# Placement of the per-group message pre-activation add within the vector engine's one-hot quad building in the fast path

A Trainium2 kernel in raw Bass, reviewed for correctness before it was run.

## The reference

~~~python
import numpy as np
import jax
import jax.numpy as jnp
def _softmax(x, axis=-1):
    return jax.nn.softmax(x, axis=axis)
def _gelu(x):
    return jax.nn.gelu(x, approximate=True)
def _silu(x):
    return jax.nn.silu(x)
def _sigmoid(x):
    return jax.nn.sigmoid(x)
def _layernorm(x, axis=-1, eps=1e-05):
    m = jnp.mean(x, axis=axis, keepdims=True)
    v = jnp.var(x, axis=axis, keepdims=True)
    return (x - m) / jnp.sqrt(v + eps)
def _scatter_add(tgt, idx, src, axis=0):
    return tgt.at[idx].add(src)
def _segment_sum(src, seg, n):
    return jax.ops.segment_sum(src, seg, n)
kernel_name = 'mk_gnn_preln_d2_gnn_r8_89a80f'
def setup_inputs(seed: int=0):
    np.random.seed(seed)
    _w = jnp.asarray
    def _rec_inputs():
        import jax
        import jax.numpy as jnp
        _gk = jax.random.key(seed)
        x = -0.0005121 + 1.001 * jax.random.normal(jax.random.fold_in(_gk, 1), (6250, 64), jnp.float32)
        _s = jax.random.randint(jax.random.fold_in(_gk, 2), (100000,), 0, 6250, jnp.int32)
        _d = jax.random.randint(jax.random.fold_in(_gk, 3), (100000,), 0, 6250, jnp.int32)
        _loop = jnp.arange(6250, dtype=jnp.int32)
        src = jnp.concatenate([_s, _d, _loop])
        dst = jnp.concatenate([_d, _s, _loop])
        _o = jnp.argsort(dst, stable=True)
        src = src[_o]
        dst = dst[_o]
        edge_attr_64 = 0.000189758 + 1.00013 * jax.random.normal(jax.random.fold_in(_gk, 11), (206250, 64), jnp.float32)
        edge_weight = jax.random.uniform(jax.random.fold_in(_gk, 13), (206250,), jnp.float32, 0.0, 0.999998)
        return (x, src, dst, edge_attr_64, edge_weight)
    x, src, dst, edge_attr_64, edge_weight = _rec_inputs()
    def _L0_gnn_setup():
        import jax, jax.numpy as jnp
        import numpy as np
        N, E = (6250, 100000)
        NODE_D, EDGE_D, HID = (64, 64, 64)
        key = jax.random.key(seed)
        ks = jax.random.split(key, 12)
        node_features = jax.random.normal(ks[0], (N, NODE_D), dtype=jnp.float32)
        edge_index = jax.random.randint(ks[1], (2, E), 0, N, dtype=jnp.int64)
        edge_features = jax.random.normal(ks[2], (E, EDGE_D), dtype=jnp.float32)
        s = 0.05
        W1 = jax.random.normal(ks[3], (NODE_D + EDGE_D, HID), dtype=jnp.float32) * s
        b1 = jax.random.normal(ks[4], (HID,), dtype=jnp.float32) * s
        W2 = jax.random.normal(ks[5], (HID, HID), dtype=jnp.float32) * s
        b2 = jax.random.normal(ks[6], (HID,), dtype=jnp.float32) * s
        U1 = jax.random.normal(ks[7], (NODE_D + HID, HID), dtype=jnp.float32) * s
        c1 = jax.random.normal(ks[8], (HID,), dtype=jnp.float32) * s
        U2 = jax.random.normal(ks[9], (HID, NODE_D), dtype=jnp.float32) * s
        c2 = jax.random.normal(ks[10], (NODE_D,), dtype=jnp.float32) * s
        return {'node_features': node_features, 'edge_index': edge_index, 'edge_features': edge_features, 'W1': W1, 'b1': b1, 'W2': W2, 'b2': b2, 'U1': U1, 'c1': c1, 'U2': U2, 'c2': c2}
    _L0_gnn_all = _L0_gnn_setup()
    _L0_gnn_in = {k: v for k, v in _L0_gnn_all.items() if k in ('W1', 'b1', 'W2', 'b2', 'U1', 'c1', 'U2', 'c2')}
    del _L0_gnn_all
    def _L1_gnn_setup():
        import jax, jax.numpy as jnp
        import numpy as np
        N_NODES = 6250
        N_EDGES = 100000
        D_FEAT = 64
        key = jax.random.key(seed)
        k1, k2, k3 = jax.random.split(key, 3)
        x = jax.random.normal(k1, (N_NODES, D_FEAT), dtype=jnp.float32)
        eidx = jax.random.randint(k2, (2, N_EDGES), 0, N_NODES, dtype=jnp.int64)
        enorm = jax.random.uniform(k3, (N_EDGES,), dtype=jnp.float32)
        return {'x': x, 'eidx': eidx, 'enorm': enorm}
    _L1_gnn_all = _L1_gnn_setup()
    _L1_gnn_in = {k: v for k, v in _L1_gnn_all.items() if k in ()}
    del _L1_gnn_all
    return {'x': x, 'src': src, 'dst': dst, 'edge_attr_64': edge_attr_64, 'edge_weight': edge_weight, 'L0_gnn_W1': _L0_gnn_in['W1'], 'L0_gnn_b1': _L0_gnn_in['b1'], 'L0_gnn_W2': _L0_gnn_in['W2'], 'L0_gnn_b2': _L0_gnn_in['b2'], 'L0_gnn_U1': _L0_gnn_in['U1'], 'L0_gnn_c1': _L0_gnn_in['c1'], 'L0_gnn_U2': _L0_gnn_in['U2'], 'L0_gnn_c2': _L0_gnn_in['c2']}
def reference(x, src, dst, edge_attr_64, edge_weight, L0_gnn_W1, L0_gnn_b1, L0_gnn_W2, L0_gnn_b2, L0_gnn_U1, L0_gnn_c1, L0_gnn_U2, L0_gnn_c2):
    import jax
    import jax.numpy as jnp
    def _L0_gnn_ref(node_features, edge_index, edge_features, W1, b1, W2, b2, U1, c1, U2, c2):
        import jax, jax.numpy as jnp
        import numpy as np
        N, E = (6250, 100000)
        NODE_D, EDGE_D, HID = (64, 64, 64)
        src = edge_index[0]
        dst = edge_index[1]
        src_features = node_features[src]
        msg_input = jnp.concatenate([src_features, edge_features], axis=-1)
        h = jax.nn.relu(msg_input @ W1 + b1)
        messages = h @ W2 + b2
        aggregated = jax.ops.segment_sum(messages, dst, num_segments=node_features.shape[0])
        update_input = jnp.concatenate([node_features, aggregated], axis=-1)
        g = jax.nn.relu(update_input @ U1 + c1)
        new_node_features = g @ U2 + c2
        return new_node_features
    def _L1_gnn_ref(x, eidx, enorm):
        import jax, jax.numpy as jnp
        import numpy as np
        N_NODES = 6250
        N_EDGES = 100000
        D_FEAT = 64
        sidx, tidx = (eidx[0], eidx[1])
        message = x[sidx] * enorm[:, None]
        res = jax.ops.segment_sum(message, tidx, num_segments=x.shape[0])
        return res
    edge_index = jnp.stack([src, dst])
    h = jnp.maximum(_layernorm(x, axis=-1), 0.0)
    x = x + _L0_gnn_ref(h, edge_index, edge_attr_64, L0_gnn_W1, L0_gnn_b1, L0_gnn_W2, L0_gnn_b2, L0_gnn_U1, L0_gnn_c1, L0_gnn_U2, L0_gnn_c2)
    h = jnp.maximum(_layernorm(x, axis=-1), 0.0)
    x = x + _L1_gnn_ref(h, edge_index, edge_weight)
    return x
_drawn_inputs = setup_inputs
def setup_inputs(seed=0):
    import zlib
    import numpy as np
    out = dict(_drawn_inputs(seed))
    spreads = {}
    factors = {'edge_attr_64': 3.034, 'L0_gnn_c1': 4.032, 'L0_gnn_b1': 2.75}
    for name, (base, spread) in spreads.items():
        noise = np.random.default_rng([zlib.crc32(name.encode()), seed]).standard_normal(out[name].shape)
        drawn = base * np.exp(spread * noise) if base else spread * noise
        out[name] = jnp.asarray(drawn.astype(out[name].dtype))
    for name, factor in factors.items():
        out[name] = (out[name] * factor).astype(out[name].dtype)
    return out
~~~

## The kernel before

This version passed the check below.

Parts that the change does not touch are left out, as marked.

~~~python
from contextlib import ExitStack
import concourse.bass as bass
from concourse import mybir
ALU = mybir.AluOpType
ACT = mybir.ActivationFunctionType
F32 = mybir.dt.float32
I32 = mybir.dt.int32
BF16 = mybir.dt.bfloat16
F16 = mybir.dt.float16
AX_X = mybir.AxisListType.X
ds = bass.ds
P = 128
D = 64
T = 8
GE = P * T
W = 40
RING = 3
TWO = 2
NP = 125
BLK = 5
CN = NP * BLK
BC = BLK * D
WT = 6
PARTS = 3
DEG = 96
FAR = -20000.0
ROUND = 12582912.0
SLACK = 31.0
WB = 112
STAGE = 4
QUAD = 4
LATE = 2
BACK = 6
SPLIT = 3
PIECES = 10
SLOTS = 4
ALONE = 6
ENGINES_SHARE = (slice(0, 112), slice(112, NP))
RAW = 4
IN_H2 = 6
EARLY = 19
BOTH = 6
LEAD = 9
def steps(eng, count, unroll, body):
# ... lines 45 to 47 left out
    with eng.Fori(1, count // unroll) as turn:
        for slot in range(unroll):
            body(turn * unroll + slot, slot)
def piped(eng, count, unroll, stages, between=None, alone=None):
    assert count % unroll == 0
    longest = max(lag for lag, _ in stages)
# ... lines 54 to 74 left out
def in_turns(eng, count, unroll, stages, alone):
    longest = max(lag for lag, _ in stages)
    whole = count // unroll
    assert alone % unroll == 0 and alone >= longest
    def step(c, s):
        for lag, body in stages:
# ... lines 81 to 95 left out
def build(nc, x, src, dst, edge_attr, edge_weight, w1, b1, w2, b2, u1, c1, u2, c2, out):
    N = x.shape[0]
    E = src.shape[0]
    NB = N // NP
    CHUNKS = NB // BLK
    FULL = E // GE
    GROUPS = FULL + 1
    OVERLAP = FULL * GE - (E - GE)
    HALF = (GROUPS // 2 + 1, GROUPS // 2 - 1)
    BATCHES = GROUPS // 2
    TILES = GROUPS * T
    COLS = 2 * T * WT
    GC = T * WT
    ROW = NB * GC
    KEYS = NB * WT
    PARAMETERS = 11
    BADS = 2 * T + 6
    WINDOWS = -(-N // W)
    assert GROUPS % 2 == 0 and HALF[0] % 2 == 0 and max(HALF) <= P and KEYS <= 512
    assert N == NB * NP and NB == CHUNKS * BLK and CHUNKS % 2 == 0 and FULL % RING == 0
    per_group = N * GE / E
    SUMMED = [min(GROUPS, -int(-(CN * (c + 1) + SLACK) // per_group) + 1) for c in range(CHUNKS)]
    READY = [SUMMED[c] + 6 for c in range(CHUNKS)]
    QUADS = GROUPS // QUAD
    GAP = 4
# ... lines 121 to 124 left out
    LATE_AT, LATE_STEP, LATE_FRONT = {}, [], []
# ... lines 126 to 128 left out
    for s in range(GROUPS):
# ... lines 130 to 132 left out
        until = min([at for at in READY if at > s] + [GROUPS])
        due = sum(READY[c] <= s and QUAD * q + QUAD + 3 <= s for c, q in waiting)
        upto = 3 if due > 2 * sum(not updating(i) for i in range(s, until)) else 2
        if len(waiting) > 1 and s < GROUPS - 2 and waiting[0][0] == waiting[1][0] and \
                s < max(READY[waiting[1][0]], QUAD * waiting[1][1] + QUAD + 3):
            continue
        while waiting and len(LATE_AT[s]) < upto:
            c, q = waiting[0]
            if s < max(READY[c], QUAD * q + QUAD + 3):
# ... lines 142 to 144 left out
            assert not late_of[q] or LATE_STEP[late_of[q][-1]] + 3 <= s
            LATE_FRONT.append(late_of[q][-1] if late_of[q] else None)
            late_of[q].append(n)
            LATE_STEP.append(s)
            LATE_AT[s].append((n, c, q))
    LATE_QUAD = [q for s in range(GROUPS) for _, _, q in LATE_AT[s]]
    def late_joined(s, first, upto):
        return upto - first == 2 and LATE_AT[s][first][1] == LATE_AT[s][first + 1][1]
    def late_place(s, i):
        many = len(LATE_AT[s])
        first = 1 if many == 3 else 0
        if i >= first and late_joined(s, first, many):
            return LATE_AT[s][i][0] % LATE
        return max(i - first, 0)
# ... lines 159 to 164 left out
    ENDS = QUADS + 1
    FINAL = CHUNKS - 1
    AHEAD = 4
    assert SUMMED[FINAL] == GROUPS and SUMMED[FINAL - 1] + GAP + 2 <= GROUPS and ready_for(BATCHES - 1)
    assert AHEAD <= SLOTS and AHEAD <= PIECES // 2
    def groups_of(q):
        return min(QUAD, GROUPS - QUAD * q)
# ... lines 172 to 175 left out
    FIRST_PIECE = [sum(len(chunks_left(i)) for i in range(q)) for q in range(ENDS + 1)]
    def has_body(b):
        return ready_for(b) < CHUNKS - 1
    STEP = int(per_group)
    def window(b):
        return 2 * STEP * (b - 1)
    SHIFT = WB - 2 * STEP
    LAST_BATCH = [max(b for b in range(BATCHES) if b == 0 or window(b) < CN * (c + 1)) for c in range(CHUNKS)]
    assert all(window(b) + WB <= N + W for b in range(BATCHES))
    table1 = nc.dram_tensor("table1", (N, D), F32, kind="Internal").ap()
    table2 = nc.dram_tensor("table2", (N, D), F32, kind="Internal").ap()
    adjacency = nc.dram_tensor("adjacency", (GROUPS, P, ROW), F32, kind="Internal").ap()
    partial = nc.dram_tensor("partial", (P, BATCHES * COLS), F32, kind="Internal").ap()
    QCOLS = QUAD * GC
    CW = BLK * GC
    tail = nc.dram_tensor("tail", (ENDS, P, QUAD * CW), F32, kind="Internal").ap()
    assert all(multiplied(b) > 0 for b in range(BATCHES))
    with ExitStack() as ctx:
        def sb(name, shape, dt=F32):
            return ctx.enter_context(nc.sbuf_tensor(name, shape, dt))
        def psum(name, shape):
            return ctx.enter_context(nc.psum_tensor(name, shape, F32))
        def sem(name):
            return ctx.enter_context(nc.semaphore(name))
# ... lines 200 to 266 left out
        QW = 2 * P
        KW = 2 * KEYS
        bld = sb("bld", [P, 2 * (QW + PARTS * QW + KW)])
        bld_bf = bld[:, :].bitcast(BF16)
        assert 2 * GROUPS * T <= 2 * (QW + PARTS * QW + KW) and PIECES * 4 * BLK * GC <= STAGE * ROW
        def quad(at, n):
            return bld_bf[:, 2 * at:2 * at + 4 * n].rearrange("p (e t) -> p e t", t=4)
# ... lines 274 to 295 left out
        ROWS = T * D
        HELD = 2 * CN
        HELD_END = HELD + (EARLY - RAW - IN_H2) * ROWS
        assert RAW * ROWS <= LATE * QUAD * CW + 2 * QCOLS and IN_H2 * ROWS <= NB * D and ROWS <= 2 * BC
        assert HELD_END <= N + W - WB and EARLY > RAW + IN_H2 >= BOTH > RAW and BOTH % RING == 0
        def flat_rows(g):
            if g < RAW:
                return late_all[:, g * ROWS:(g + 1) * ROWS]
            if g < RAW + IN_H2:
                return h2_all[:, (g - RAW) * ROWS:(g - RAW + 1) * ROWS]
            at = N + HELD + (g - RAW - IN_H2) * ROWS
            return nodes[:, at:at + ROWS]
        def rows_of(g):
# ... lines 309 to 342 left out
        build_pair = [pair[2], pair[3]]
        assert max(SPLIT * NP, BC, 2 * QCOLS) <= 2 * QCOLS and 2 * QCOLS + 2 * W <= 512
        final_g = [pair[2][:, 0, :], pair[2][:, 1, :]]
        final_up = pair[2][:, 0, :]
# ... lines 347 to 349 left out
        RAW_DVE = ("summed", "mean", "cent", "var", "rstd", "made")
        RAW_ACT = ("sq", "std", "kept")
# ... lines 352 to 480 left out
        def edge_row(place):
            return E - GE if isinstance(place, int) and place == 0 else (place - 1) * GE
        def first_of(h):
            return h * HALF[0]
# ... lines 485 to 492 left out
        def back_loads(n):
            return sum(LATE_FRONT[i] is not None or ready_for(2 * LATE_QUAD[i]) > 0
                       for i in range(n % BACK, n + 1, BACK))
        def half_of(bank, i):
# ... lines 497 to 513 left out
        def _(sp):
# ... lines 515 to 554 left out
            def load_late(n, c, q, fresh):
                if n == 0:
                    sp.wait_ge(pre_made, RAW)
                if fresh:
                    for half in range(STAGE // 2):
# ... lines 560 to 564 left out
                front = LATE_FRONT[n]
                if front is not None:
                    sp.wait_ge(late_stored[front % BACK], 16 * (front // BACK + 1))
                elif ready_for(2 * q):
                    for b in (2 * q, 2 * q + 1):
                        i = direct_upto(b)
                        sp.wait_ge(s_stored[i % 2], 16 * ((i + 1) // 2))
                if front is not None or ready_for(2 * q):
                    if n >= BACK:
                        sp.wait_ge(late_stored[n % BACK], 16 * (n // BACK))
# ... lines 575 to 580 left out
            def load_partial(q):
                wait_count(sp, u_kept, q - SLOTS + 1)
                if q < QUADS and late_of[q]:
                    n = late_of[q][-1]
                    sp.wait_ge(late_stored[n % BACK], 16 * (n // BACK + 1))
# ... lines 586 to 603 left out
            def fast_groups():
                for g in range(SLOTS):
                    load_ea(g, g % TWO)
                for s in range(GROUPS):
                    if s % 2 == 0 and 2 <= s <= GROUPS:
                        store_adjacency(s // 2 - 1)
                    if s % 2 == 0 and s >= 4:
                        b = s // 2 - 2
                        if b < BATCHES and ready_for(b):
                            store_partial(b)
                    for n, c, q in LATE_AT.get(s - 1, []):
# ... lines 615 to 664 left out
        def _(pool):
# ... lines 666 to 689 left out
            def gather(table, g, to):
                for t in range(T):
                    pool.indirect_dma_start(
                        out=to[:, t, :], out_offset=None, in_=table,
                        in_offset=bass.IndirectOffsetOnAxis(ap=idx[:, g, t:t + 1], axis=0),
                    ).then_inc(gathered[g % RING], 16)
            def landed(g):
                wait_count(pool, gathered[g % RING], (g // RING + 1) * 16 * T)
            def fast_gather(g):
                if g >= EARLY + RING:
                    pool.wait_ge(pre_made, g - RING + 1)
                elif g >= RING:
                    landed(g - RING)
                    if g >= LEAD:
                        pool.wait_ge(pre_made, g - LEAD + 1)
                gather(x if g < RAW else table1, g, rows_of(g))
            def gather1(g):
                if g >= RING:
# ... lines 708 to 713 left out
            pool.wait_ge(idx_loaded, 32)
            for g in range(RAW):
                fast_gather(g)
            pool.wait_ge(kept_act, 4)
            for s in range(2):
                pool.wait_ge(t1_stored[s], 16 * CHUNKS)
            for g in range(RAW, BOTH):
                fast_gather(g)
            pool.wait_ge(fast_made, 2)
# ... lines 723 to 738 left out
        def _(act):
# ... lines 740 to 750 left out
            act.dma_start(idx[:, 0, :], src[E - GE:E].rearrange("(p t) -> p t", t=T)).then_inc(idx_loaded, 16)
            act.dma_start(idx[:, 1:RAW, :], src[0:(RAW - 1) * GE].rearrange("(g p t) -> p g t", p=P, t=T)
                          ).then_inc(idx_loaded, 16)
            act.dma_start(w1a[0:D, :], w1[0:D, :]).then_inc(w1_loaded, 16)
# ... lines 755 to 780 left out
            def keep_sources():
                for j in range(4):
                    keep(j, idx, RAW if j < 2 else 0)
            def clear(first, last, cleared):
                act.activation(sums1[:, first:last], ones[:, 0:1].to_broadcast([P, last - first]), ACT.Copy,
# ... lines 786 to 827 left out
            def keep_tiles(g, j):
                i = g * (T // 2) + j
                if j == 0 and g % 2 == 0 and g >= STAGE:
                    half, pairs = g // 2 % (STAGE // 2), range(g // 2 % (STAGE // 2), g // 2, STAGE // 2)
                    wait_count(act, adj_stored[half], 16 * sum(has_body(b) for b in pairs))
# ... lines 833 to 865 left out
            def fast_groups():
# ... lines 867 to 871 left out
                for s in range(GROUPS):
                    if s < GROUPS:
                        for j in range(2):
                            keep_tiles(s, j)
                        make_hid_fast(s, s % TWO)
                        if s + 1 < RAW:
                            square_raw(s + 1)
                        for j in range(2, T // 2):
                            keep_tiles(s, j)
                            if s + 1 < RAW and j == 2:
                                root_raw(s + 1)
                        if s + 1 < RAW:
                            keep_raw(s + 1)
                        if s == EARLY + 1:
# ... lines 886 to 888 left out
                        if s + 2 < GROUPS:
                            keep_turned_ea(s + 2, s % TWO)
                    if s % 2 == 1 and s >= 3:
                        b = (s - 3) // 2
                        if b < BATCHES and ready_for(b):
                            keep_partial(b)
                    for c in range(CHUNKS):
# ... lines 896 to 951 left out
        def _(pe):
# ... lines 953 to 1108 left out
            def late_products(s, first, upto):
                joined = late_joined(s, first, upto)
                for i in range(first, upto, 2 if joined else 1):
                    n, c, q = LATE_AT[s][i]
                    if i == first:
                        wait_count(pe, late_kept, n)
                        wait_count(pe, x1_made, sum(SUMMED[k] < s for k in range(CHUNKS)))
                        wait_count(pe, acc_added, s if len(LATE_AT[s]) == 3 and first == 0 else s + 1)
                    pe.wait_ge(h2_staged, c + 1)
                    pe.wait_ge(late_loaded[n % LATE], 16 * (n // LATE + 1))
# ... lines 1119 to 1168 left out
            def fast_groups():
# ... lines 1170 to 1174 left out
                for s in range(GROUPS):
                    if s < GROUPS:
                        for t in range(4):
                            build_tile(s, t)
                        if RAW <= s + 1 < GROUPS:
                            pe.wait_ge(pre_made, s + 1)
                            make_q(s + 1, (s + 1) % TWO, q_bank)
# ... lines 1182 to 1188 left out
                        sum_hid(s, s % TWO)
                        if s + 1 < RAW:
                            turn_raw(s + 1)
                            pe.wait_ge(pre_made, s + 1)
                            make_raw_q(s + 1, (s + 1) % TWO, q_bank)
                    b = s // 2 - 1
                    if 0 <= b < BATCHES and ready_for(b):
                        direct(b, s % 2)
                    if s == GROUPS - 1:
# ... lines 1198 to 1210 left out
            def multiply(q):
                bank, many = end_bank[q % 2], groups_of(q)
                wait_count(pe, u_kept, q - 1)
                for i, c in enumerate(chunks_left(q)):
# ... lines 1215 to 1219 left out
                    held = piece[0:NP, slot, 0:many * CW].rearrange("p (g h c) -> p g h c", g=many, c=GC)
                    odd = c == CHUNKS - 1 and len(chunks_left(q)) % 2
                    for h in range(BLK - odd):
                        k = c * BLK + h
                        last = pe.matmul(half_of(bank, i + h)[:, 0:many * GC], h2[:, k * D:(k + 1) * D], held[:, :, h, :],
                                         start=(i == 0 and h < 2), stop=(not odd and k >= NB - 2))
                    if odd:
                        of = many // 2
# ... lines 1228 to 1320 left out
        def _(dve):
            def centre(n):
                def body(c, slot):
# ... lines 1324 to 1326 left out
                    wait_step(dve, ln_sum, k)
                    dve.tensor_scalar(of_chunk(mean, c), of_chunk(row_sum, c), 1.0 / D, None,
                                      ALU.mult).then_inc(ln_mean, 1)
                    wait_step(dve, ln_mean, k)
# ... lines 1331 to 1381 left out
            for h in range(2):
                dve.tensor_scalar(t_off[:, h, :], t_base[:, h, :], base[:, h:h + 1], None,
                                  ALU.subtract).then_inc(t_off_made, 1)
            dve.wait_ge(lowest_set, 2)
# ... lines 1386 to 1388 left out
            dve.wait_ge(t_range_made, 4)
            dve.tensor_scalar(t_bad[:, :, :], t_min[:, :, :], 0.0, None, ALU.is_lt).then_inc(t_bad_made, 1)
            dve.wait_ge(t_off_made, 2)
            dve.tensor_tensor(t_end[:, :, :], t_off[:, :, :], t_max[:, :, :], ALU.add).then_inc(t_off_made, 1)
# ... lines 1393 to 1396 left out
            for h in range(2):
                n = HALF[h]
                dve.tensor_scalar(t_pos[:, h, :], t_off[:, h, :], delta[:, h:h + 1], None,
                                  ALU.add).then_inc(t_pos_made, 1)
                dve.tensor_scalar(bad[0:n, 2 * T + 2 + h:2 * T + 3 + h], delta[0:n, h:h + 1], -0.5, None,
                                  ALU.is_lt).then_inc(bad_made, 1)
                dve.tensor_scalar(bad[0:n, 2 * T + 4 + h:2 * T + 5 + h], delta[0:n, h:h + 1], WB - W + 0.5, None,
                                  ALU.is_gt).then_inc(bad_made, 1)
            for h in range(2):
# ... lines 1406 to 1430 left out
            for h in range(2):
                n = HALF[h]
                dve.wait_ge(hi_made, h + 1)
                dve.tensor_scalar(hi_g[0:n, h, :], hi_g[0:n, h, :], ROUND, None, ALU.add).then_inc(hi_made, 1)
            for h in range(2):
                n = HALF[h]
                dve.wait_ge(hi_made, h + 3)
                dve.tensor_scalar(hi_g[0:n, h, :], hi_g[0:n, h, :], -ROUND, None, ALU.add).then_inc(hi_made, 1)
            for h in range(2):
                n = HALF[h]
# ... lines 1441 to 1462 left out
            dve.wait_ge(bad_counted, 1)
            dve.tensor_scalar(fast_f[:, :], bad_all[:, :], 0.5, None, ALU.is_lt).then_inc(fast_made, 1)
            dve.wait_ge(fast_made, 1)
            dve.tensor_copy(fast_i[:, :], fast_f[:, :]).then_inc(fast_made, 1)
            dve.tensor_scalar(base[:, :], base[:, :], fast_f[:, :], None, ALU.mult).then_inc(base_set, 1)
            dve.tensor_tensor(twice[:, :], ident[:, 0:D], ident[:, D:P], ALU.add).then_inc(twice_made, 1)
            dve.wait_ge(base_set, 1)
            for h in range(2):
                n = HALF[h]
                dve.tensor_scalar(rel_g[0:n, h, :], dst_i[0:n, h, :], base[0:n, h:h + 1], None,
                                  ALU.subtract).then_inc(rel_masked if h else rel_made, 1)
                if h == 0:
# ... lines 1475 to 1479 left out
            dve.tensor_tensor(w_left, wgt, part[0][:, :, :], ALU.subtract).then_inc(w_split, 1)
            dve.wait_ge(w_split, 2)
            dve.tensor_copy(part[1][:, :, :], w_left).then_inc(w_split, 1)
            dve.wait_ge(w_split, 3)
            dve.tensor_tensor(w_left, w_left, part[1][:, :, :], ALU.subtract).then_inc(w_split, 1)
            dve.wait_ge(w_split, 4)
            dve.tensor_copy(part[2][:, :, :], w_left).then_inc(w_split, 1)
            dve.wait_ge(base_made, 1)
            dve.wait_ge(kept_act, 20)
            dve.wait_ge(w_split, 5)
            dve.wait_ge(consts_set, 9)
            dve.wait_ge(sums_cleared, 3)
            fast = dve.value_load(fast_i[0:1, 0:1], min_val=0, max_val=1)
            iota_bc = iota[:, 0:W].rearrange("p (o w) -> p o w", o=1).to_broadcast([P, T, W])
            def over_window(ap):
                return ap.rearrange("p (t o) -> p t o", o=1).to_broadcast([P, T, W])
            def over(ap, n):
                return ap.rearrange("p (o t) -> p o t", o=1).to_broadcast([P, n, 4])
            def at_group(table, g):
                return table[:, g, :] if isinstance(g, int) else table[:, ds(g, 1), :].rearrange("p o t -> p (o t)")
            def add_product(g, place, bank):
                slot = place % TWO
                gathered_wait(dve, g, place % RING, BOTH)
                wait_step(dve, q_made, g)
                wait_step(dve, hid_made, g - TWO)
                dve.tensor_tensor(pre[:, slot, :, :], rows[:, place % RING, :, :],
                                  bank.rearrange("p (t f) -> p t f", f=D), ALU.add).then_inc(pre_made, 1)
            def add_fast(g):
                slot = g % TWO
                if g >= RAW:
                    gathered_wait(dve, g, g % RING, 0)
                else:
                    dve.wait_ge(q_made, g + 1)
                of = q_bank.rearrange("p (t f) -> p t f", f=D)
                if g < RAW:
                    dve.tensor_copy(pre[:, slot, :, :], of).then_inc(pre_made, 1)
                else:
                    dve.tensor_tensor(pre[:, slot, :, :], rows_of(g), of, ALU.add).then_inc(pre_made, 1)
            def centre_raw(g):
                of = rows_of(g)
                gathered_wait(dve, g, g % RING, 0)
                dve.tensor_reduce(e_sum[:, :], of, AX_X, ALU.add).then_inc(raw_dve, 1)
                dve.wait_ge(raw_dve, after_raw(RAW_DVE, "summed", g))
                dve.tensor_scalar(e_mean[:, :], e_sum[:, :], 1.0 / D, None, ALU.mult).then_inc(raw_dve, 1)
                dve.wait_ge(raw_dve, after_raw(RAW_DVE, "mean", g))
                dve.tensor_tensor(of, of, spread(e_mean[:, :], D), ALU.subtract).then_inc(raw_dve, 1)
            def variance_raw(g):
                dve.wait_ge(raw_act, after_raw(RAW_ACT, "sq", g))
                dve.tensor_reduce(e_var[:, :], sq_all[:, 0:ROWS].rearrange("p (t f) -> p t f", f=D), AX_X,
                                  ALU.add).then_inc(raw_dve, 1)
            def normalise_raw(g):
                of = rows_of(g)
                dve.wait_ge(raw_act, after_raw(RAW_ACT, "std", g))
                dve.reciprocal(e_rstd[:, :], e_std[:, :]).then_inc(raw_dve, 1)
                dve.wait_ge(raw_dve, after_raw(RAW_DVE, "rstd", g))
                dve.scalar_tensor_tensor(out=of, in0=of, scalar=0.0, in1=spread(e_rstd[:, :], D), op0=ALU.max,
                                         op1=ALU.mult).then_inc(raw_dve, 1)
            def make_hot(g):
                dve.tensor_tensor(hot[:, g % TWO, :, :], iota_bc, over_window(rel[:, g, :]),
                                  ALU.is_equal).then_inc(hot_made, 1)
            def add_sums(g):
                start = dve.value_load(base_row[0:1, g:g + 1], min_val=0, max_val=N)
                to, count = sums1[:, ds(start, W)], nodes[DEG:DEG + 1, ds(start, W)]
                wait_step(dve, group_done, g)
                wait_step(dve, acc_added, g - 1)
                dve.tensor_tensor(to, to, sum_bank[:, 0:W], ALU.add)
                dve.tensor_tensor(count, count, sum_bank[DEG:DEG + 1, W:2 * W], ALU.add).then_inc(acc_added, 1)
            def sum_hot(g):
                wait_step(dve, hot_made, g)
                dve.tensor_reduce(hot_sum[:, g % TWO, :], hot[:, g % TWO, :, :].rearrange("p t w -> p w t"), AX_X,
                                  ALU.add).then_inc(hot_summed, 1)
            def make_quad(q, take=None):
                g, t = q // 2, q % 2 * 4
                def keys_of(u):
                    return dve.tensor_scalar(hot_key[q % 2][:, u, :], iota_key[:, :], key[:, g, t + u:t + u + 1], None,
                                             ALU.is_equal)
                dve.tensor_tensor(hot_eq[q % 2], iota_lo[:, :, :], over(lo[:, g, t:t + 4], P),
                                  ALU.is_equal).then_inc(eq_made, 1)
                wait_count(dve, pair_built, 2 * (q - 1))
                for k in range(PARTS):
                    keys_of(k)
                    if k == 0:
                        if take is not None:
                            add_fast(take)
                        dve.wait_ge(eq_made, q + 1)
                    dve.tensor_tensor(hot_w[q % 2][k], hot_eq[q % 2], over(part[k][:, g, t:t + 4], P), ALU.mult)
                keys_of(PARTS).then_inc(quad_made, 1)
            def add_up(c, up):
                wait_step(dve, up_made, c)
                dve.tensor_tensor(chunked(x_all, c), chunked(x_all, c), up, ALU.add).then_inc(x1_made, 1)
                wait_step(dve, x1_made, c)
            def stage_h2(c, slot):
                normalise(2, c, chunked(row_all, c), h2_staged)
            def keep_late(s, first, upto):
                for i in range(first, upto):
                    n, c, q = LATE_AT[s][i]
                    if i == first:
                        dve.wait_ge(late_done, n + upto - first)
                    at = late_place(s, i) * QCOLS
                    to, of = late_sum[n % BACK], mid_bank[:, at:at + QCOLS]
                    if LATE_FRONT[n] is not None or ready_for(2 * q):
                        dve.wait_ge(late_back[n % BACK], 16 * back_loads(n))
                        dve.tensor_tensor(to, of, to, ALU.add).then_inc(late_kept, 1)
                    else:
                        if n >= BACK:
                            dve.wait_ge(late_stored[n % BACK], 16 * (n // BACK))
                        dve.tensor_copy(to, of).then_inc(late_kept, 1)
            def fast_groups():
                centre_raw(0)
                make_quad(0)
                variance_raw(0)
                normalise_raw(0)
                make_quad(1)
                for s in range(GROUPS):
                    if 1 <= s <= GROUPS:
                        add_sums(s - 1)
                    if s < RAW:
                        add_fast(s)
                    if s < GROUPS:
                        make_hot(s)
                    if s + 1 < RAW:
                        centre_raw(s + 1)
                    if s == EARLY + 8:
                        dve.wait_ge(sums_cleared, 8)
                    if s < GROUPS:
                        sum_hot(s)
                    many = len(LATE_AT.get(s - 1, []))
                    keep_late(s - 1, 1 if many == 3 else 0, many)
                    for q in (2 * s + 2, 2 * s + 3):
                        if q < 2 * GROUPS:
                            make_quad(q, s + 1 if q % 2 == 1 and s + 1 >= RAW else None)
                        if q % 2 == 0 and s + 1 < RAW:
                            variance_raw(s + 1)
                            normalise_raw(s + 1)
                        if q % 2 == 0 and len(LATE_AT.get(s, [])) == 3:
                            keep_late(s, 0, 1)
                    for c in range(CHUNKS):
                        if s == SUMMED[c] + 3:
                            add_up(c, mid_bank[0:NP, 0:BC])
                            centre(2)(c, 0)
                        if s == SUMMED[c] + 4:
                            variance(2)(c, 0)
                        if s == SUMMED[c] + 5:
                            stage_h2(c, 0)
                add_sums(GROUPS - 1)
                add_up(FINAL, final_up[0:NP, 0:BC])
                centre(2)(FINAL, 0)
                variance(2)(FINAL, 0)
                stage_h2(FINAL, 0)
                many = len(LATE_AT[GROUPS - 1])
                keep_late(GROUPS - 1, 1 if many == 3 else 0, many)
            def keep_u(q):
                many = groups_of(q)
                dve.wait_ge(piece_used, FIRST_PIECE[q + 1])
                dve.wait_ge(s_loaded[q % SLOTS], 16 * (q // SLOTS + 1))
                if q == 0:
                    dve.wait_ge(pads_cleared, 1)
                wait_count(dve, u_turned, q - 1)
                dve.tensor_tensor(u_side[:, q % 2, 0:many * D].rearrange("p (g c) -> p g c", g=many)[:, :, 0:GC],
                                  end_bank[q % 2][:, 0:many * GC].rearrange("p (g c) -> p g c", g=many),
                                  s_back[:, q % SLOTS, 0:many * GC].rearrange("p (g c) -> p g c", g=many),
                                  ALU.add).then_inc(u_kept, 1)
            def place(b):
                wide_by = 2 * WB if b == 0 else WB
                if b == 0:
                    dve.wait_ge(off_shifted, 1)
                wait_count(dve, f_made, b - 3)
                dve.tensor_scalar(place_hot[:, b % 4, 0:wide_by], iota[:, 0:wide_by], node_off[:, b:b + 1], None,
                                  ALU.is_equal).then_inc(place_made, 1)
            def put(b):
                dve.wait_ge(f_made, b + 1)
                wait_count(dve, acc2_added, b)
                if b == 0:
                    last = acc_wide[:, N + W - WB:N + W]
                    dve.tensor_tensor(last, last, add_bank[0][:, 0:WB], ALU.add)
                first, at = (0, WB) if b == 0 else (window(b), 0)
                to, of = acc_wide[:, first:first + WB], add_bank[b % 2][:, at:at + WB]
                dve.tensor_tensor(to, to, of, ALU.add).then_inc(acc2_added, 1)
            def fast_end():
                dve.wait_ge(pair_built, TILES // 2)
                dve.memset(bld[:, 768:768 + 4 * P], 0.0).then_inc(pads_cleared, 1)
                dve.wait_ge(cols_kept, 1)
                dve.tensor_scalar(node_off[D:P, 0:1], node_off[D:P, 0:1], float(SHIFT), None,
                                  ALU.add).then_inc(off_shifted, 1)
                dve.wait_ge(acc2_cleared, CHUNKS)
                for i in range(ENDS + 3):
                    if i < ENDS:
                        keep_u(i)
                    for b in batches_of(i - 2):
                        put(b)
                    for b in batches_of(i):
                        place(b)
                    for c in range(CHUNKS):
                        if i == LAST_BATCH[c] // 2 + 3:
                            dve.wait_ge(a_turned, c + 1)
                            dve.tensor_tensor(chunked(x_all, c), chunked(x_all, c), mid_bank[0:NP, 0:BC],
                                              ALU.add).then_inc(out_staged, 1)
            def windows(acc, m, g, done, weigh):
                n0 = (g + done) * WINDOWS
                dve.tensor_copy(key_now[:, :], at_group(rel, g)).then_inc(key_moved, 1)
                moved0 = (g + done) * (WINDOWS + 1)
                with dve.Fori(0, WINDOWS) as k:
                    dve.wait_ge(key_moved, moved0 + k + 1)
                    dve.tensor_tensor(hot[:, 0, :, :], iota_bc, over_window(key_now[:, :]),
                                      ALU.is_equal).then_inc(whot_made, 1)
                    dve.wait_ge(whot_made, n0 + k + 1)
                    if weigh:
                        dve.tensor_tensor(hot[:, 0, :, :], hot[:, 0, :, :], over_window(at_group(wgt_by_row, g)),
                                          ALU.mult).then_inc(whot_weighed, 1)
                    dve.tensor_scalar(key_now[:, :], key_now[:, :], -float(W), None,
                                      ALU.add).then_inc(key_moved, 1)
                    dve.wait_ge(wseg_made, n0 + k + 1)
                    to = acc[:, ds(k * W, W)]
                    dve.tensor_tensor(to, to, pair[3][0:m, 0, 0:W], ALU.add).then_inc(wacc_added, 1)
                    dve.wait_ge(wacc_added, n0 + k + 1)
            def slow1(g, place):
                add_product(g, place, pair[place % TWO][:, 1, :])
                windows(acc1, D + 1, g, 0, False)
                dve.wait_ge(group_done, g + 1)
            def slow2(g, slot):
                windows(acc2, D, g, GROUPS, True)
                dve.wait_ge(group_done, g + 1 + GROUPS)
            def slow_up(c, slot):
                add_up(c, tall(slot))
            def slow_out(c, slot):
                wait_step(dve, a_turned, c)
                dve.tensor_tensor(chunked(x_all, c), chunked(x_all, c), tall(slot),
                                  ALU.add).then_inc(out_staged, 1)
            with dve.If(fast > 0):
                fast_groups()
                fast_end()
            with dve.Else():
                dve.wait_ge(sums_cleared, 8)
                in_turns(dve, GROUPS, TWO * RING, ((3, slow1),), ALONE)
                dve.wait_ge(wgt_loaded, 112)
                dve.nop().then_inc(turn_made, 1)
                piped(dve, CHUNKS, 2, ((2, variance(2)), (1, slow_up), (1, centre(2)), (2, stage_h2)), alone=4)
                dve.wait_ge(acc2_cleared, 1)
                steps(dve, FULL, RING, slow2)
                slow2(FULL, 0)
                dve.nop().then_inc(turn_made, 1)
                steps(dve, CHUNKS, 2, slow_out)
_INS = ['x', 'src', 'dst', 'edge_attr_64', 'edge_weight', 'L0_gnn_W1', 'L0_gnn_b1', 'L0_gnn_W2', 'L0_gnn_b2',
        'L0_gnn_U1', 'L0_gnn_c1', 'L0_gnn_U2', 'L0_gnn_c2']
def kernel(**inputs):
    import numpy as _np
    import concourse.bacc as _bacc
    from concourse import mybir as _mybir
    from concourse.bass_utils import run_bass_kernel_spmd as _run
    nc = _bacc.Bacc("TRN2", target_bir_lowering=False, num_devices=1)
    arrays, args = {}, []
    for name in _INS:
        a = _np.ascontiguousarray(inputs[name])
        arrays[f"in_{name}_dram"] = a
        args.append(nc.dram_tensor(f"in_{name}_dram", a.shape, _mybir.dt.from_np(a.dtype), kind="ExternalInput").ap())
    shape = _np.asarray(inputs['x']).shape
    args.append(nc.dram_tensor("out_0_dram", shape, _mybir.dt.float32, kind="ExternalOutput").ap())
    build(nc, *args)
    r = _run(nc, [arrays], core_ids=[0])
    return r.results[0]["out_0_dram"]
~~~

## The change

In the fast path the vector engine interleaves `add_fast(s + 1)`, the sum of gathered source rows and the edge product in `q_bank`, with the one-hot quads that feed the adjacency build. The change attaches that add to the first quad of the next group, `2 * s + 2`, instead of the second, `2 * s + 3`. `pre_made` then rises half a group earlier. ScalarE can start the hidden activation sooner, and the tensor engine and the gather ring are released sooner.

~~~diff
--- before.py
+++ after.py
@@ -1606,9 +1606,9 @@
                     many = len(LATE_AT.get(s - 1, []))
                     keep_late(s - 1, 1 if many == 3 else 0, many)
                     for q in (2 * s + 2, 2 * s + 3):
                         if q < 2 * GROUPS:
-                            make_quad(q, s + 1 if q % 2 == 1 and s + 1 >= RAW else None)
+                            make_quad(q, s + 1 if q % 2 == 0 and s + 1 >= RAW else None)
                         if q % 2 == 0 and s + 1 < RAW:
                             variance_raw(s + 1)
                             normalise_raw(s + 1)
                         if q % 2 == 0 and len(LATE_AT.get(s, [])) == 3:
~~~

## The check

The check is the build for the chip, then a run in the instruction-level simulator with its race detector on. The run must end, and the outputs must be finite and agree with the reference within bounds. The ways it can end:

A. it passes
B. a data race: two accesses to the same memory (SBUF, PSUM or DRAM) that nothing orders, a PSUM bank conflict among them
C. a semaphore race: a wait that different increments can meet, or an increment or clear that is not ordered with a wait and can change what the wait sees
D. deadlock or hang: instructions wait on each other for ever, whether the build finds the cycle, the simulator stops, or the run times out
E. NaN or inf turns up in an output or on the way
F. wrong values: finite, but they differ from the reference by more than the check allows
G. a read of memory that was never written or still holds another tile's data, or an access out of bounds
H. the build refuses the kernel: no space, an operand or instruction that the hardware rules do not allow, or a check of the builder such as low-precision accumulation
I. the chip stops the program with an error

## The review, before the run

The change moves one DVE instruction group: `add_fast(s + 1)`, for `s + 1 >= RAW`, now runs inside `make_quad(2s + 2)`. It reads `q_bank` (PSUM, written by PE) and `rows_of(g)` (written by gather DMAs). It writes `pre` slot `(s + 1) % 2`.

**Gathered rows.** `gathered_wait(dve, g, g % RING, 0)` is still issued directly before the read. Reuse of rows is released by `pre_made`, which is still attached to the add. Safe.

**`pre` slot.** Its former content, group s-1, is read by `make_hid_fast(s - 1)` on ACT. DVE step s begins with `add_sums(s - 1)`, which waits for `group_done`. The `sum_hid(s - 1)` behind that semaphore needs the finished hidden tile. The slot is therefore free at either quad. Safe.

**Counts and deadlock.** `pre_made` still rises once per group and in the same order: g < RAW from the plain call, then 4, 5, and so on. PE's `pe.wait_ge(pre_made, s + 1)` before `make_q(s + 1, ...)` needs only `add_fast(s)`, which is now earlier. No new cycle appears. The last add, `s + 1 = GROUPS - 1`, sits under `q < 2 * GROUPS` for both parities.

**Hot buffers.** `hot_eq`, `hot_w` and `hot_key` alternate on `q % 2`, and the `pair_built` wait that protects `hot_w` and `hot_key` is unchanged. `wait_ge(eq_made, q + 1)` still precedes the multiply.

**`q_bank`, the place that deserves the least trust.** For `g < RAW`, `add_fast` says `dve.wait_ge(q_made, g + 1)`. For `g >= RAW` it waits only for the gather. The slow `add_product` has a separate `wait_step(dve, q_made, g)` after its own `gathered_wait`, so that helper is not expected to cover the product. On the fast path the order between `make_q(g)` and the add must come from another wait, and the only candidate in `make_quad` is `wait_count(dve, pair_built, 2 * (q - 1))`.

A quad is four tiles, hence two pairs, and a group has four pairs. PE step s runs `build_tile(s, t)` for t 0..3, then `make_q(s + 1, ...)`. The second four tiles apparently follow in the omitted lines, before `sum_hid`.
- Old place, q = 2s + 3: the wait is for 4s + 4 pairs. That includes tiles 4..7 of group s, issued after `make_q(s + 1)`. PE matmuls complete in order, so the product is complete.
- New place, q = 2s + 2: the wait is for 4s + 2 pairs, satisfied by tiles 0..3 of group s. These are issued before `make_q(s + 1)`.

First trip: s = 3, q = 8, g = 4. DVE waits for `pair_built >= 14`, which is 12 pairs of groups 0..2 plus two of group 3. PE reaches 14 and only then starts `make_q(4)`. DVE runs `keys_of(0)` and then reads all of `q_bank`.

Other waits that might order this do not.
- `add_sums(2)` waits for `group_done` of group 2, which comes before PE step 3.
- The gather of group 4 does not depend on `make_q(4)`.
- `keep_late(s - 1)` could help if late products follow `make_q` on PE. However, READY[0] is about 29, because 656 / 31.03 gives SUMMED[0] = 23, plus 6. `LATE_AT` is therefore empty at s = 3 and for some 25 steps more.

So a PE write and a DVE read of one PSUM bank have no path between them. The PSUM page of the Trainium skill says the hardware does not arbitrate such an overlap, and a software semaphore must separate the accesses. If DVE ran early it would add the previous group's product and still raise `pre_made`. If it usually runs late the values may come out right, but the accesses remain unordered and the race detector should report them.

**Shapes, dtypes, numerics.** Unchanged.

Chances: A 5%, B 88%, C 1%, D 1%, E 0.5%, F 3%, G 1%, H 0.3%, I 0.2%.

Forecast: B

## The result

The version failed with a data race.

~~~text
PsumBankConflict: PSUM bank conflict (core 0): DVE READ(pair0) and the earlier PE WRITE(pair0) both use PSUM bank 1, partitions 0-31, and nothing orders them: the earlier instruction is PE instruction #404 and engine DVE is only synchronized with PE instructions through #400. Two engines may not access one 2048-byte PSUM bank within the same 32-partition quadrant at the same time, reads included and whether or not their bytes overlap (here partitions 0-127 on PE and 0-127 on DVE): the bank is one single-ported RAM per partition and the hardware does not arbitrate. On trn2 the NEFF runs to completion and NRT reports TRAINIUM_NC_ERROR_TYPE_PSUM_COLLISION (NRT_EXEC_COMPLETED_WITH_ERR, code 1004), a colliding read can return corrupted data and a colliding Activation or DVE write is mostly dropped; measured for every pairing of a PE write, an Activation read or write and a DVE read or write in one block, clean across quadrants and across banks. Order the two with a semaphore wait, or put them on different banks. (neuron-cc's scheduler fences such pairs, in a pass concourse does not run; Tile serializes the accesses to each PSUM bank.)
Prior Instruction I-22549 :  PE Matmult out=[dt.float32@pair0_set+896:[[1024, 128], [1, 128]]] in=[dt.float32@w1b2_set:[[128, 128], [1, 128]], dt.float32@rings_set+384:[[4112, 128], [1, 128]]] start_tensor_calc=True stop_tensor_calc=True tile_size=(128, 128) tile_position=(0, 0)  update:S[q_made]++1
Current Instruction I-39354 : DVE TensorTensor wait:S[gathered1]>=256 out=[dt.float32@rings_set+1024:[[4112, 128], [1, 512]]] in=[dt.float32@h2_set:[[3200, 128], [1, 512]], dt.float32@pair0_set+512:[[1024, 128], [1, 512]]] op=AluOpType.add  update:S[pre_made]++1
~~~

## The repair

A later version passed the same check. Against the failing version:

~~~diff
--- before.py
+++ after.py
@@ -1502,20 +1502,19 @@
                 gathered_wait(dve, g, place % RING, BOTH)
                 wait_step(dve, q_made, g)
                 wait_step(dve, hid_made, g - TWO)
                 dve.tensor_tensor(pre[:, slot, :, :], rows[:, place % RING, :, :],
                                   bank.rearrange("p (t f) -> p t f", f=D), ALU.add).then_inc(pre_made, 1)
             def add_fast(g):
                 slot = g % TWO
                 if g >= RAW:
                     gathered_wait(dve, g, g % RING, 0)
-                else:
-                    dve.wait_ge(q_made, g + 1)
+                dve.wait_ge(q_made, g + 1)
                 of = q_bank.rearrange("p (t f) -> p t f", f=D)
                 if g < RAW:
                     dve.tensor_copy(pre[:, slot, :, :], of).then_inc(pre_made, 1)
                 else:
                     dve.tensor_tensor(pre[:, slot, :, :], rows_of(g), of, ALU.add).then_inc(pre_made, 1)
             def centre_raw(g):
                 of = rows_of(g)
                 gathered_wait(dve, g, g % RING, 0)
                 dve.tensor_reduce(e_sum[:, :], of, AX_X, ALU.add).then_inc(raw_dve, 1)
~~~

## Why

The fault is a read of `q_bank` on DVE that lost its order against the PE write when it moved from quad `2 * s + 3` to quad `2 * s + 2`. For `g >= RAW`, the failing `add_fast` waits only for the gather. The line `dve.wait_ge(q_made, g + 1)` sits under `else:` and serves only `g < RAW`.

The tool names the trip. The DVE instruction waits `S[gathered1]>=256`. With RING = 3 and T = 8, the count `(g // RING + 1) * 16 * T` is 256 on semaphore 1 when g = 4. Its first input is `h2_set` at offset 0 with 512 columns. That is `rows_of(4)`, since `(g - RAW) * ROWS` is 0. So this is `add_fast(4)`, the first trip the diff affects: s = 3, q = 8.

The PE instruction writes `pair0_set+896`, the last 128 columns of the 512 that DVE reads, and updates `q_made`. `add_fast(3)` had already waited for `q_made` 4, so the unordered write belongs to a later product. Product 5 cannot start before `pre_made` reaches 5, which this add itself provides. The write is therefore the end of `make_q(4)`.

The one other wait ahead of the add in `make_quad` is `wait_count(dve, pair_built, 2 * (q - 1))`. A quad is two pairs.
- At q = 9, the old place, it asks for 16 pairs, all of groups 0 to 3. Tiles 4 to 7 of group 3 must stand in the left-out lines after `make_q(4)`, and PE completes matmuls in order. The product was thus ordered indirectly.
- At q = 8, the new place, it asks for 14 pairs, ending with tiles 0 to 3 of group 3. PE issues those before `make_q(4)`, so the wait says nothing about it.

The message says DVE is synchronised through PE #400 and the write is #404. That fits a product of four 128-column matmuls right after the fourth tile, although the body of `make_q` is left out.

The repair deletes `else:` and moves `dve.wait_ge(q_made, g + 1)` out to the function's level, so every group waits for its product. For g = 4 the wait is `q_made >= 5`. The increment is on the matmul the message names, and matmuls complete in order, so the whole product has landed before DVE reads.

This cures the fault, since it adds the missing dependency. Groups below RAW behave as before. The changed condition `q % 2 == 0` is not touched by the repair, so the early placement passes the check once the wait exists. The gather wait is still needed for the rows and has no part in the fault.

Going back to `q % 2 == 1` also passes, as the version before shows, but it leaves the order hanging on the quad's `pair_built` count.

The message reports one conflict, so it does not show whether later trips also conflict, or whether any value would have been wrong. The tool calls the PE write the earlier instruction, so at this trip the simulator had the write first. The bodies of `gathered_wait`, `wait_count` and `make_q` and the definition of `q_bank` are left out above; their roles are read from their use and from the message.

## On a chip

Yes, it could do harm. The Trainium skill's PSUM page says a TensorE write and a VectorE read of one bank and quadrant at the same time raise `PSUM_COLLISION` with status 1004, and the read can return wrong data. By the code, a DVE read that ran wholly before the product would add the bank's older contents without any error; how the two engines would fall in time on a chip is not run.

## The review in hindsight

The review named the fault, the buffer and the first trip. The deciding step was to ask what ordered `q_bank` once the `q_made` wait was seen to cover only `g < RAW`, and then to count `pair_built` at both places: "the wait is for 4s + 4 pairs" against "the wait is for 4s + 2 pairs". The numbers it gave for s = 3, q = 8, g = 4 match the `gathered1>=256` and the `h2_set` offset in the message.

It also ruled out other orderings (`group_done`, the gather, late products) one by one instead of assuming none existed. It allowed that the values might come out right, which agrees with the tool calling the PE write the earlier one.

One step is looser than the rest. The `pre` slot is called safe because `sum_hid(s - 1)` stands behind `group_done`, but the lines that raise `group_done` are left out above, so that link was taken as given. The passing repair, which keeps the early placement, bears the conclusion out.

## What to carry to other kernels

When an instruction moves earlier in one engine's program, name the wait that ordered each of its operands before the move, and recount that wait at the new place. A wait meant for another buffer may have covered the operand only because of what the producing engine issued before the counted instruction. A reader of a PSUM bank that TensorE writes should have a wait that covers the last producing matmul; the semaphore that this matmul itself raises is the plainest one. If such a wait stands on one branch only, find what covers the other branch.
